# A change to a kernel

A Trainium2 kernel in Tile. Each change is traced through the code before it is run; then its result is given, and at the end why.

## The inputs

From the reference program:

~~~python
kernel_name = 'mk_recurrent_d2_jaxref_r8_923da4'
~~~

The reference program's inputs, by name, type and shape:

~~~text
L0_attn_x: float32 [16, 256, 128]
L0_attn_conv_w: float32 [128, 1, 4]
L0_attn_conv_b: float32 [128]
L0_attn_W_r: float32 [128, 128]
L0_attn_b_r: float32 [128]
L0_attn_W_i: float32 [128, 128]
L0_attn_b_i: float32 [128]
L0_attn_log_a: float32 [128]
L0_attn_W_out: float32 [128, 128]
L0_attn_gamma: float32 [128]
L0_ffn_ln1_g: float32 [128]
L0_ffn_ln1_b: float32 [128]
L0_ffn_w_qkv: float32 [128, 384]
L0_ffn_b_qkv: float32 [384]
L0_ffn_w_o: float32 [128, 128]
L0_ffn_b_o: float32 [128]
L0_ffn_ln2_g: float32 [128]
L0_ffn_ln2_b: float32 [128]
L0_ffn_gate_w: float32 [128, 8]
L0_ffn_gate_b: float32 [8]
L0_ffn_W1: float32 [8, 128, 512]
L0_ffn_b1: float32 [8, 512]
L0_ffn_W2: float32 [8, 512, 128]
L0_ffn_b2: float32 [8, 128]
L1_attn_qkv_w: float32 [384, 128]
L1_attn_q_norm_w: float32 [8]
L1_attn_q_norm_b: float32 [8]
L1_attn_k_norm_w: float32 [8]
L1_attn_k_norm_b: float32 [8]
L1_attn_proj_w: float32 [128, 128]
L1_attn_proj_b: float32 [128]
L1_ffn_w_gate: float32 [352, 128]
L1_ffn_w_up: float32 [352, 128]
L1_ffn_w_down: float32 [128, 352]
~~~

## The kernel

This version passes the check below. Parts that the changes do not touch are left out, as marked.

~~~python
from contextlib import ExitStack
import numpy as np
import concourse.bass as bass
import concourse.tile as tile
from concourse import mybir
from concourse._compat import with_exitstack
from concourse.masks import make_identity
F32 = mybir.dt.float32
F32R = mybir.dt.float32r
U32 = mybir.dt.uint32
AF = mybir.ActivationFunctionType
ALU = mybir.AluOpType
AX = mybir.AxisListType
P = 128
D = 128
B = 16
L = 256
NTOK = B * L
TB = 512
NBLK = NTOK // TB
NT = TB // P
NS = TB // L
H = 16
DK = D // H
E = 8
DFF = 512
NFC = DFF // P
I1 = 352
# ... lines 29 to 32 left out
V_QNW, V_QNB, V_KNW, V_KNB, V_BV = 14, 15, 16, 17, 18
V_B1 = 19
V_B2 = V_B1 + E * NFC
NV = V_B2 + E
R_GAMMA, R_BO, R_PB, R_GB, R_IOTA = 0, 128, 256, 384, 392
NR = 400
W_R, W_I, W_OUT, W_QKV, W_O, W_QKV1, W_P1, W_GATE = 0, 128, 256, 384, 768, 896, 1280, 1408
NW = 1416
KS, KST = 24, 26
@with_exitstack
def recurrent_block_kernel(
# ... lines 44 to 51 left out
    wgu: bass.AP,
    wdn: bass.AP,
    out: bass.AP,
):
    nc = tc.nc
    cp = ctx.enter_context(tc.tile_pool(name="cp", bufs=1))
    p1 = ctx.enter_context(tc.tile_pool(name="p1", bufs=1))
    p2 = ctx.enter_context(tc.tile_pool(name="p2", bufs=2))
    p3 = ctx.enter_context(tc.tile_pool(name="p3", bufs=3))
    sm = ctx.enter_context(tc.tile_pool(name="sm", bufs=3))
    dram = ctx.enter_context(tc.tile_pool(name="dram", bufs=1, space=bass.MemoryType.DRAM))
    psum = ctx.enter_context(tc.tile_pool(name="psum", bufs=8, space=bass.MemoryType.PSUM))
    def bank(name):
        return psum.tile([P, TB], F32, tag="bank", name=name)
    def tok(name, tag, pool=p1, bufs=None):
        return pool.tile([P, NT, D], F32, tag=tag, name=name, bufs=bufs)
    def tmp(name, dtype=F32):
        return p1.tile([P, TB], dtype, tag="tmp", name=name, bufs=13)
    def ttok(name):
        return tmp(name).rearrange("p (t d) -> p t d", t=NT)
    def load_x(i, name):
        xb = ttok(f"{name}{i}")
        nc.sync.dma_start(
            out=xb, in_=x[i * TB : (i + 1) * TB, :].rearrange("(t p) d -> p t d", p=P)
        )
        return xb
    xb0 = load_x(0, "xa")
# ... lines 79 to 83 left out
    row = cp.tile([P, NR], F32, name="row")
    nc.scalar.dma_start(out=row, in_=rows.partition_broadcast(P))
    ident = cp.tile([P, P], F32, name="ident")
    make_identity(nc, ident)
    identr = cp.tile([P, P], F32R, name="identr")
    nc.vector.tensor_copy(identr, ident)
    neghalf = cp.tile([P, 1], F32, name="neghalf")
    nc.gpsimd.memset(neghalf, -0.5)
    def v(c, n=1):
        return vec[:, c : c + n]
    def bc(ap, k):
        return ap.unsqueeze(2).to_broadcast([ap.shape[0], ap.shape[1], k])
    def bt(ap, k):
        return ap.unsqueeze(1).to_broadcast([ap.shape[0], k, ap.shape[1]])
    def pmul(dst, a, b):
        nc.gpsimd.tensor_tensor(dst, a, b, ALU.mult)
    def padd(dst, a, b):
        nc.gpsimd.tensor_tensor(dst, a, b, ALU.add)
    def psub(dst, a, b):
        nc.gpsimd.tensor_tensor(dst, a, b, ALU.subtract)
    def inv_sqrt(dst, src, mul, eps):
        nc.gpsimd.tensor_scalar(dst, src, mul, eps, ALU.mult, ALU.add)
        nc.gpsimd.tensor_tensor(dst, dst, neghalf.to_broadcast(list(dst.shape)), ALU.pow)
    def normalize(dst, src, eps, name):
        st = sm.tile([P, NT, 6], F32, tag="st", name=f"st_{name}")
        mv = sm.tile([P, NT, 2], F32, tag="mv", name=f"mv_{name}")
        rstd = sm.tile([P, NT], F32, tag="rstd", name=f"rstd_{name}")
        for t in range(NT):
            nc.vector.bn_stats(st[:, t, :], src[:, t, :])
# ... lines 113 to 122 stand in the diff
            nc.tensor.transpose(pt[:, t * P : (t + 1) * P], src[:, t, :], ident)
        return pt
    def fp4(src, n, name, parts=P, twice=False):
        nb = n // 16
        am = sm.tile([P, nb], F32, tag="q_am", name=f"am_{name}", bufs=2)[:parts]
        rs = sm.tile([P, nb], F32, tag="q_rs", name=f"rs_{name}", bufs=2)[:parts]
        y = p1.tile([P, n], F32, tag="q_y", name=f"y_{name}")[:parts]
        g = p1.tile([P, n], F32, tag="q_g", name=f"g_{name}")[:parts]
        def blocks(ap):
            return ap.rearrange("p (b k) -> p b k", k=16)
        nc.vector.tensor_reduce(am, blocks(src), AX.X, ALU.max, apply_absolute_value=True)
        nc.vector.tensor_scalar(am, am, 1.0 / 6.0, 2e-12 if twice else 1e-12, ALU.mult, ALU.max)
        nc.vector.tensor_scalar(rs, am, 1.0 + 2.0**-22, None, ALU.mult)
        nc.vector.reciprocal(rs, rs)
# ... lines 137 to 147 stand in the diff
    w2s = cp.tile([P, E, NFC, D], F32, name="w2s")
    def load_experts():
        for e in range(E):
            raw = p1.tile([P, DFF], F32, tag="hid", name=f"w1raw{e}", bufs=6)
            nc.sync.dma_start(out=raw, in_=w1[e])
            nc.vector.tensor_copy(w1h[:, e, :], raw)
            psub(w1l[:, e, :], raw, w1h[:, e, :].bitcast(F32))
            if e % 2:
                nc.sync.dma_start(
                    out=w2s[:, e - 1 : e + 1], in_=w2[e - 1 : e + 1].rearrange("e (c p) d -> p e c d", p=P)
                )
    la = cp.tile([P, 6], F32, name="la")
    z = v(V_LOGA)
    nc.scalar.activation(la[:, 0:1], z, AF.Abs)
    nc.scalar.activation(la[:, 0:1], la[:, 0:1], AF.Exp, scale=-1.0)
    nc.vector.tensor_scalar(la[:, 1:2], la[:, 0:1], 1.0, None, ALU.add)
    nc.vector.tensor_scalar(la[:, 2:3], la[:, 1:2], 1.0, None, ALU.subtract)
    nc.vector.tensor_sub(la[:, 2:3], la[:, 0:1], la[:, 2:3])
    nc.vector.reciprocal(la[:, 3:4], la[:, 1:2])
# ... lines 167 to 169 left out
    nc.vector.scalar_tensor_tensor(la[:, 5:6], z, 0.0, la[:, 4:5], ALU.min, ALU.subtract)
    c4 = cp.tile([P, 1], F32, name="c4")
    nc.vector.tensor_scalar(c4, la[:, 5:6], 4.0, None, ALU.mult)
    sv = cp.tile([P, 5], F32, name="sv")
    for k, (c, f) in enumerate(
        ((V_BR, 0.5), (V_BI, 0.5), (V_BQ, SCALE), (V_QNW, SCALE), (V_QNB, SCALE))
    ):
        nc.vector.tensor_scalar(sv[:, k : k + 1], v(c), f, None, ALU.mult)
    wq = wm[:, W_QKV : W_QKV + P]
    nc.vector.tensor_scalar(wq, wq, SCALE, None, ALU.mult)
    for ap in (row[:, R_GAMMA : R_GAMMA + D], row[:, R_PB : R_PB + D], wm[:, W_P1 : W_P1 + D]):
        nc.vector.tensor_scalar(ap, ap, 0.5, None, ALU.mult)
    bo = cp.tile([P, D], F32, name="bo")
    bvb = tmp("bvb")[:, :D]
    nc.vector.tensor_copy(bvb, v(V_BV).to_broadcast([P, D]))
    pbo = bank("pbo")
    nc.tensor.matmul(pbo[:, :D], bvb, wm[:, W_O : W_O + P], start=True, stop=True)
    nc.vector.tensor_tensor(bo, pbo[:, :D], row[:, R_BO : R_BO + D], ALU.add)
    wqk1 = wm[:, W_QKV1 : W_QKV1 + 2 * D].rearrange("p (h d) -> p h d", d=DK)
    wmu = sm.tile([P, 2 * H], F32, tag="wmu", name="wmu", bufs=1)
    nc.vector.tensor_reduce(wmu, wqk1, AX.X, ALU.add)
    nc.vector.tensor_scalar(wmu, wmu, 1.0 / DK, None, ALU.mult)
    nc.vector.tensor_tensor(wqk1, wqk1, bc(wmu, DK), ALU.subtract)
    wguT = cp.tile([P, 2 * I1], F32, name="wguT")
    wdT = cp.tile([P, 3, D], F32, name="wdT")
    CH = [(0, P), (P, P), (2 * P, I1 - 2 * P)]
    def load_gate():
# ... lines 197 to 203 stand in the diff
                    pt[:, n * 88 : (n + 1) * 88], wq[:, n * D : (n + 1) * D], ident[:88, :88]
                )
# ... lines 206 to 212 stand in the diff
            nc.scalar.copy(wdT[:kn, c, :], pt[:kn, c * P : (c + 1) * P])
    vxs = [cp.tile([P, NT, H * 24], F32, name=f"vx{k}") for k in range(2)]
    for vx in vxs:
        nc.gpsimd.memset(vx, 0.0)
        vxv = vx.rearrange("p t (n a c) -> p (t n) a c", a=3, c=16)
        nc.gpsimd.memset(vxv[:, :, 0::2, DK : DK + 1], 1.0)
    qds = [dram.tile([4, P, TB], F32, name=f"qd{k}") for k in range(4)]
    kds = [dram.tile([4, P, TB], F32, name=f"kd{k}") for k in range(4)]
    def fill_operands():
        one, zero = tmp("one")[: KST - KS, :], tmp("zero")[: 32 - KS, :]
        nc.gpsimd.memset(one, 1.0)
        nc.gpsimd.memset(zero, 0.0)
        for d, r, src in [(d, KS, zero) for d in qds + kds] + [(d, KS, one) for d in kds]:
# ... lines 226 to 232 stand in the diff
        pt = transposed(xn, f"x{i}")
        ptv = pt.rearrange("p (s l) -> p s l", s=NS)
        xpad = p1.tile([P, NS, L + 3], F32, tag="xpad", name=f"xpad{i}")
        nc.gpsimd.memset(xpad[:, :, 0:3], 0.0)
        nc.scalar.copy(xpad[:, :, 3:], ptv)
# ... lines 238 to 248 stand in the diff
            nc.tensor.matmul(pg, wm[:, w0 : w0 + P], xc, start=True, stop=True)
            gt = tmp(f"gate_{nm}{i}")
# ... lines 251 to 268 stand in the diff
                po[:, t, :], hs[:, t * P : (t + 1) * P], wm[:, W_OUT : W_OUT + P], start=True, stop=True
            )
        sq = ttok(f"sq{i}")
        ms = sm.tile([P, NT], F32, tag="ms", name=f"ms{i}")
# ... lines 273 to 278 stand in the diff
                s0[:, t, :],
                po[:, t, :],
                ms[:, t : t + 1],
                row[:, R_GAMMA : R_GAMMA + D],
# ... lines 283 to 289 stand in the diff
            ("Q", parts[0], qds[2 * lay + i % 2], (0, 0, 1)),
            ("K", parts[1], kds[2 * lay + i % 2], (0, 1, 0)),
        ):
# ... lines 293 to 313 stand in the diff
            nc.tensor.matmul(
                pq, wm[:, W_QKV + k * P : W_QKV + (k + 1) * P], hT, start=True, stop=True
            )
            hi = tmp(f"{nm}hi{i}", F32R)
            lo = tmp(f"{nm}lo{i}", F32R)
# ... lines 319 to 326 stand in the diff
                pv[:, t, :],
                hT[:, t * P : (t + 1) * P],
                wm[:, W_QKV + 2 * P : W_QKV + 3 * P],
                start=True,
                stop=True,
            )
        nc.scalar.copy(
# ... lines 334 to 341 stand in the diff
        nms = sm.tile([P, 2, 2, H], F32R, tag="nms", name=f"nms{nm_}", bufs=2)
        for qc in range(2):
            for jp in range(2):
                for g in range(4):
                    r = 32 * g
                    ps = bank(f"ps{nm_}{qc}{jp}{g}").rearrange("p (j k) -> p j k", j=2)
                    for jj in range(2):
                        j = 2 * jp + jj
                        nc.tensor.matmul(
                            ps[:, jj, :],
                            QA[r : r + KS, j, qc * P : (qc + 1) * P],
                            KA[r : r + KS, j, :],
                            start=True,
                            stop=True,
                        )
                    h = 8 * jp + g
# ... lines 358 to 368 stand in the diff
                pn[:, qc * P : (qc + 1) * P], nms[:, qc].rearrange("p a h -> p (a h)"), identr
            )
        nmT = sm.tile([32, L], F32R, tag="nmT", name=f"nmT{nm_}", bufs=2)
        nc.scalar.copy(nmT, pn.bitcast(F32))
        nd = dram.tile([2, 4, 4, L], F32, tag="nd", name=f"nd{nm_}", bufs=3)
        nc.sync.dma_start(out=nd.rearrange("a j g t -> (a j g) t"), in_=nmT.bitcast(F32))
        for a in range(2):
# ... lines 376 to 419 stand in the diff
                nc.tensor.transpose(pq[:, c, b, :], oTs[:, b, c * P : (c + 1) * P], ident)
        pqv = pq.rearrange("p c b (h m) -> p (c b h) m", m=16)
        rd = sm.tile([P, 2 * H], F32, tag="rd", name=f"rd{nm_}", bufs=2)
        nc.vector.reciprocal(rd, pqv[:, :, DK])
        nc.vector.tensor_tensor(
            ons[lay, i][:, 2 * s : 2 * s + 2, :].rearrange("p t (h d) -> p (t h) d", d=DK),
            pqv[:, :, :DK],
# ... lines 427 to 438 stand in the diff
            nc.tensor.matmul(
                po[:, t, :], oT[:, t * P : (t + 1) * P], wm[:, w0 : w0 + P], start=True, stop=True
# ... lines 441 to 464 stand in the diff
        psub(hl, h2T, hh.bitcast(F32))
        pl = bank(f"pl{i}")[:, : NT * E].rearrange("p (t e) -> p t e", t=NT)
        for t in range(NT):
            nc.tensor.matmul(
                pl[:, t, :], h2T[:, t * P : (t + 1) * P], wm[:, W_GATE : W_GATE + E], start=True, stop=True
# ... lines 470 to 549 stand in the diff
            pq = bank(f"pqkv{i}_{t}")[:, : 3 * D]
            nc.tensor.matmul(
                pq, xnT[:, t * P : (t + 1) * P], wm[:, W_QKV1 : W_QKV1 + 3 * D], start=True, stop=True
            )
            nc.scalar.copy(qk[:, t, :], pq[:, : 2 * D])
            nc.scalar.copy(
# ... lines 556 to 569 stand in the diff
                AX.X,
# ... lines 571 to 606 stand in the diff
            hh = p1.tile([P, 2, I1], F32, tag="hh", name=f"hh{i}_{t2}")
            for tt in range(2):
                t = 2 * t2 + tt
                pu = [bank(f"pu{i}_{t}{a}")[:, :I1] for a in range(2)]
                for a in range(2):
                    nc.tensor.matmul(
                        pu[a],
                        xqT[:, t * P : (t + 1) * P],
                        wguT[:, a * I1 : (a + 1) * I1],
                        start=True,
# ... lines 617 to 626 stand in the diff
                hqT = p1.tile([P, 3, P], F32, tag="hqT", name=f"hqT{i}_{t}", bufs=2)
                for c, (k0, kn) in enumerate(CH):
# ... lines 629 to 713 stand in the diff
    n = {k: np.asarray(a) for k, a in inputs.items()}
    l0 = {k[8:]: a for k, a in n.items() if k.startswith("L0_attn_")}
    f0 = {k[7:]: a for k, a in n.items() if k.startswith("L0_ffn_")}
    l1 = {k[8:]: a for k, a in n.items() if k.startswith("L1_attn_")}
    f1 = {k[7:]: a for k, a in n.items() if k.startswith("L1_ffn_")}
    shape = l0["x"].shape
    def col(a):
        return a.reshape(-1, 1)
    vecs = np.concatenate(
        [
            l0["conv_w"].reshape(D, 4),
            col(l0["conv_b"]),
            col(l0["b_r"]),
            col(l0["b_i"]),
            col(l0["log_a"]),
            col(f0["ln1_g"]),
            col(f0["ln1_b"]),
            col(f0["b_qkv"][:D]),
            col(f0["b_qkv"][D : 2 * D]),
# ... lines 733 to 738 left out
            col(f0["b_qkv"][2 * D :]),
            f0["b1"].reshape(E * NFC, P).T,
# ... lines 741 to 744 left out
    rows = np.concatenate(
        [l0["gamma"], f0["b_o"], l1["proj_b"], f0["gate_b"], np.arange(E, dtype=np.float32)]
# ... lines 747 to 760 left out
    arrays = {
        "x": l0["x"].reshape(NTOK, D),
# ... lines 763 to 767 left out
        "wgu": np.concatenate([f1["w_gate"], f1["w_up"]], axis=0),
        "wdn": f1["w_down"],
# ... lines 770 to 772 left out
    args = [nc.dram_tensor(k, a.shape, F32, kind="ExternalInput").ap() for k, a in arrays.items()]
    args.append(nc.dram_tensor("out_x", (NTOK, D), F32, kind="ExternalOutput").ap())
# ... lines 775 to 778 left out
~~~

## The check

Each version is built for the chip and then run in the instruction-level simulator with its race detector on. The run must end, and the outputs must be finite and agree with the reference within bounds. A version can fail by a data race, a semaphore race, a deadlock, NaN or inf, wrong values, a read of memory that it has not written, or a refusal by the build. The simulator fills memory that was never written with NaN and refuses most reads of bytes that still belong to an earlier tile. Tile gives a tile its slot at its first write; tiles of one tag take their slots in the order in which the code first writes them, while other ready work may be reordered; a deadlock over slots is found when the kernel is built.

## Change 1, to the kernel above

~~~diff
--- before.py
+++ after.py
@@ -113,10 +113,12 @@
         for t in range(NT):
             nc.vector.bn_aggr(mv[:, t, :], st[:, t, :])
         inv_sqrt(rstd, mv[:, :, 1], 1.0, eps)
+        yield 0.0, 3.8
         for t in range(NT):
             nc.vector.tensor_scalar(
                 dst[:, t, :], src[:, t, :], mv[:, t, 0:1], rstd[:, t : t + 1], ALU.subtract, ALU.mult
             )
+        yield 0.0, 1.8
     def transposed(src, name):
         pt = bank(f"pt_{name}")
         for t in range(NT):
@@ -137,11 +139,13 @@
         if twice:
             nc.vector.tensor_scalar(am, am, 0.5, None, ALU.mult)
         pmul(blocks(y), blocks(src), bc(rs, 16))
+        yield 0.0, 2.0 + n / 300
         nc.vector.tensor_scalar(g.bitcast(U32), y.bitcast(U32), EXPO, None, ALU.bitwise_and)
         nc.vector.tensor_scalar(g, g, 1.0, 1.5 * 2.0**22, ALU.max, ALU.mult)
         padd(y, y, g)
         psub(y, y, g)
         pmul(blocks(y), blocks(y), bc(am, 16))
+        yield 0.0, 1.5 + n / 120
         return y
     w1h = cp.tile([P, E, DFF], F32R, name="w1h")
     w1l = cp.tile([P, E, DFF], F32R, name="w1l")
@@ -197,7 +201,7 @@
         raw_gu = p1.tile([P, 2, 4, D], F32, tag="qk", name="raw_gu")[:88]
         nc.sync.dma_start(out=raw_gu, in_=wgu.rearrange("(a n p) k -> p a n k", p=88, a=2))
         for a in range(2):
-            wq = fp4(raw_gu[:, a].rearrange("p n k -> p (n k)"), 4 * D, f"wgu{a}", parts=88)
+            wq = yield from fp4(raw_gu[:, a].rearrange("p n k -> p (n k)"), 4 * D, f"wgu{a}", parts=88)
             pt = bank(f"ptw{a}")
             for n in range(4):
                 nc.tensor.transpose(
@@ -206,7 +210,7 @@
             nc.scalar.copy(wguT[:, a * I1 : (a + 1) * I1], pt[:, :I1])
         raw_d = p1.tile([P, I1], F32, tag="qk", name="raw_d")
         nc.sync.dma_start(out=raw_d, in_=wdn)
-        wq = fp4(raw_d, I1, "wdn")
+        wq = yield from fp4(raw_d, I1, "wdn")
         pt = bank("ptwd")
         for c, (k0, kn) in enumerate(CH):
             nc.tensor.transpose(pt[:kn, c * P : (c + 1) * P], wq[:, k0 : k0 + kn], ident)
@@ -226,7 +230,11 @@
             nc.scalar.dma_start(
                 out=d.rearrange("j (g r) t -> r (j g) t", g=4)[r : r + src.shape[0]], in_=bt(src, 16)
             )
-    xns, s0s, x2s, x1s, xn1s, s1s = {}, {}, {}, {}, {}, {}
+    done = {}
+    clock = [0.0]
+    def tell(*key, after=0.0):
+        done[key] = clock[0] + after
+    xns, s0s, x2s, x1s, xn1s, s1s, g1s = {}, {}, {}, {}, {}, {}, {}
     ops, ons = {}, {}
     def recurrence(i):
         xn = xns.pop(i)
@@ -238,11 +246,12 @@
         xc = tmp(f"xc{i}")
         xcv = xc.rearrange("p (s l) -> p s l", s=NS)
         nc.scalar.activation(xcv, ptv, AF.Identity, bias=v(V_CONVB), scale=v(V_CONVW + 3))
+        yield 0.45, 2.0
         for j in range(2, -1, -1):
             nc.vector.scalar_tensor_tensor(
                 xcv, xpad[:, :, j : j + L], v(V_CONVW + j), xcv, ALU.mult, ALU.add
             )
-        yield 1.0
+        yield 0.0, 2.5
         gates = []
         for k, (w0, nm) in enumerate(((W_R, "r"), (W_I, "i"))):
             pg = bank(f"pg{nm}{i}")
@@ -251,18 +260,21 @@
             nc.scalar.activation(gt, pg, AF.Tanh, bias=sv[:, k : k + 1], scale=0.5)
             gates.append(gt)
         a, inp = gates
+        nc.scalar.activation(a, a, AF.Exp, bias=c4, scale=c4)
+        yield 1.8, 4.5
         nc.vector.scalar_tensor_tensor(inp, inp, 1.0, xc, ALU.add, ALU.mult)
-        nc.scalar.activation(a, a, AF.Exp, bias=c4, scale=c4)
         bs = tmp(f"bs{i}")
         nc.vector.scalar_tensor_tensor(bs, a, -1.0, a, ALU.mult, ALU.mult)
         nc.vector.tensor_scalar(bs, bs, 1.0, 0.0, ALU.add, ALU.max)
+        yield 0.0, 2.5
         nc.scalar.activation(bs, bs, AF.Sqrt, scale=0.25)
         pmul(bs, bs, inp)
-        yield 1.0
+        yield 0.0, 4.0
         hs = tmp(f"hs{i}")
         for s in range(NS):
             sl = slice(s * L, (s + 1) * L)
             nc.vector.tensor_tensor_scan(hs[:, sl], a[:, sl], bs[:, sl], 0.0, ALU.mult, ALU.add)
+        yield 0.0, 1.5
         po = bank(f"pout{i}").rearrange("p (t d) -> p t d", t=NT)
         for t in range(NT):
             nc.tensor.matmul(
@@ -273,6 +285,7 @@
         for t in range(NT):
             nc.scalar.activation(sq[:, t, :], po[:, t, :], AF.Square, accum_out=ms[:, t : t + 1])
         inv_sqrt(ms, ms, 1.0 / D, 1e-6)
+        yield 0.9, 4.5
         s0 = s0s[i] = tok(f"s0{i}", "s0")
         for t in range(NT):
             nc.vector.scalar_tensor_tensor(
@@ -283,7 +296,7 @@
                 ALU.mult,
                 ALU.mult,
             )
-        yield 1.0
+        tell("s0", i)
     def gather(key, parts):
         lay, i = key
         for nm, (hi, lo), d, order in (
@@ -293,21 +306,25 @@
             dv = d.rearrange("j (g r) t -> (j g) r t", g=4)
             for t, o in enumerate(order):
                 nc.sync.dma_start(out=dv[:, 8 * t : 8 * t + 8, :], in_=(hi, lo)[o].bitcast(F32))
-            for s in range(NS):
-                A = p1.tile([P, 4, L], F32R, tag=f"{nm}A", name=f"{nm}A{lay}_{i}_{s}", bufs=3)
-                nc.sync.dma_start(out=A.bitcast(F32), in_=d[:, :, s * L : (s + 1) * L].rearrange("j r t -> r j t"))
-                ops.setdefault((lay, i, s), []).append(A)
-        ons[key] = tok(f"on{lay}_{i}", "on", p2)
+        tell("qk", lay, i, after=8.0)
+    def load_operands(lay, i, s):
+        for nm, ds in (("Q", qds), ("K", kds)):
+            A = p1.tile([P, 4, L], F32R, tag=f"{nm}A", name=f"{nm}A{lay}_{i}_{s}", bufs=3)
+            d = ds[2 * lay + i % 2][:, :, s * L : (s + 1) * L]
+            nc.sync.dma_start(out=A.bitcast(F32), in_=d.rearrange("j r t -> r j t"))
+            ops.setdefault((lay, i, s), []).append(A)
+        tell("ops", lay, i, s, after=6.0)
     def prepare_0(i):
         xb = load_x(i, "xa") if i else xb0
+        yield 0.0, 4.0
         xn = xns[i] = tok(f"xn{i}", "xn", p2)
-        normalize(xn, xb, 1e-5, f"a{i}")
+        yield from normalize(xn, xb, 1e-5, f"a{i}")
         hp = ttok(f"hp{i}")
-        normalize(hp, xn, 1e-5, f"b{i}")
+        yield from normalize(hp, xn, 1e-5, f"b{i}")
         pt = transposed(hp, f"h{i}")
         hT = tmp(f"hT{i}")
         nc.scalar.activation(hT, pt, AF.Identity, bias=v(V_LN1B), scale=v(V_LN1G))
-        yield 1.0
+        yield 0.45, 2.0
         parts = []
         for k, (nm, b) in enumerate((("q", sv[:, 2:3]), ("k", v(V_BK)))):
             pq = bank(f"p{nm}{i}")
@@ -319,8 +336,9 @@
             nc.scalar.activation(hi, pq, AF.Identity, bias=b)
             nc.vector.scalar_tensor_tensor(lo, pq, b, hi.bitcast(F32), ALU.add, ALU.subtract)
             parts.append((hi, lo))
+            yield 0.9, 1.0
         gather((0, i), parts)
-        yield 1.0
+        yield ("v", 0, i - 1)
         pv = bank(f"pv{i}").rearrange("p (t d) -> p t d", t=NT)
         for t in range(NT):
             nc.tensor.matmul(
@@ -334,8 +352,9 @@
             vxs[0].rearrange("p t (n a c) -> p (t n) a c", a=3, c=16)[:, :, 0::2, :DK],
             pv.rearrange("p t (n a d) -> p (t n) a d", a=2, d=DK),
         )
-        yield 1.0
+        yield 0.9, 1.0
     def largest(lay, i, s):
+        yield ("ops", lay, i, s)
         nm_ = f"{lay}_{i}_{s}"
         QA, KA = ops[lay, i, s]
         nm = sm.tile([P, 2, H], F32, tag="nm", name=f"nm{nm_}", bufs=2)
@@ -358,11 +377,12 @@
                     nc.vector.tensor_reduce(
                         nm[:, qc, h : h + 5 : 4], ps, AX.X, ALU.max, negate=True
                     )
-                    yield 1.0
+                    yield 0.23, S_PACE
             nc.vector.tensor_copy(nms[:, qc, 0, :], nm[:, qc, :])
             nc.vector.tensor_tensor(
                 nms[:, qc, 1, :], nm[:, qc, :], nms[:, qc, 0, :].bitcast(F32), ALU.subtract
             )
+        yield 0.0, 1.0
         pn = bank(f"pn{nm_}").bitcast(F32R)[:32, :L]
         for qc in range(2):
             nc.tensor.transpose(
@@ -376,44 +396,55 @@
             nc.sync.dma_start(
                 out=QA.bitcast(F32)[KS + a : P : 32, :, :], in_=nd[a].rearrange("j g t -> g j t")
             )
-        yield 1.0
+        tell("m", lay, i, s, after=7.0)
+        yield 0.2, 0.0
     def weigh(lay, i, s):
+        yield ("m", lay, i, s)
         nm_ = f"{lay}_{i}_{s}"
         QA, KA = ops.pop((lay, i, s))
         vx = vxs[lay]
+        if s == 0:
+            ons[lay, i] = tok(f"on{lay}_{i}", "on", p2)
         po = bank(f"po{nm_}").rearrange("p (b q) -> p b q", b=2)
+        ee = {}
+        def weights(h):
+            j, r = h // 4, 32 * (h % 4)
+            ps = bank(f"pst{nm_}{h}").rearrange("p (c q) -> p c q", c=2)
+            for kc in range(2):
+                nc.tensor.matmul(
+                    ps[:, kc, :],
+                    KA[r : r + KST, j, kc * P : (kc + 1) * P],
+                    QA[r : r + KST, j, :],
+                    start=True,
+                    stop=True,
+                )
+            ee[h] = p1.tile([P, 2, L], F32, tag="ee", name=f"ee{nm_}{h}", bufs=6)
+            nc.scalar.activation(ee[h], ps, AF.Exp)
+        def sums(b, jj, kc):
+            for gg in range(4):
+                h = 8 * b + 2 * gg + jj
+                c = 48 * (h // 2) + 16 * jj
+                nc.tensor.matmul(
+                    po[32 * gg : 32 * gg + 32, b, :],
+                    vx[:, 2 * s + kc, c : c + 32],
+                    ee[h][:, kc, :],
+                    start=(jj == 0 and kc == 0),
+                    stop=(jj == 1 and kc == 1),
+                )
         for b in range(2):
             for jj in range(2):
-                ee = {}
                 for gg in range(4):
-                    h = 8 * b + 2 * gg + jj
-                    j, r = h // 4, 32 * (h % 4)
-                    ps = bank(f"pst{nm_}{h}").rearrange("p (c q) -> p c q", c=2)
-                    for kc in range(2):
-                        nc.tensor.matmul(
-                            ps[:, kc, :],
-                            KA[r : r + KST, j, kc * P : (kc + 1) * P],
-                            QA[r : r + KST, j, :],
-                            start=True,
-                            stop=True,
-                        )
-                    ee[gg] = p1.tile([P, 2, L], F32, tag="ee", name=f"ee{nm_}{h}", bufs=6)
-                    nc.scalar.activation(ee[gg], ps, AF.Exp)
-                    yield 1.0
+                    weights(8 * b + 2 * gg + jj)
+                    yield 0.23, W_PACE
                 for kc in range(2):
-                    for gg in range(4):
-                        h = 8 * b + 2 * gg + jj
-                        c = 48 * (h // 2) + 16 * jj
-                        nc.tensor.matmul(
-                            po[32 * gg : 32 * gg + 32, b, :],
-                            vx[:, 2 * s + kc, c : c + 32],
-                            ee[gg][:, kc, :],
-                            start=(jj == 0 and kc == 0),
-                            stop=(jj == 1 and kc == 1),
-                        )
-                yield 1.0
+                    sums(b, jj, kc)
+                    yield 0.5, 0.5
+        tell("w", lay, i, s)
+        if s:
+            tell("v", lay, i)
         oTs = p1.tile([P, 2, L], F32, tag="oTs", name=f"oTs{nm_}")
         nc.scalar.copy(oTs, po)
+        yield 0.0, 1.3
         pq = bank(f"pqn{nm_}").rearrange("p (c b m) -> p c b m", c=2, b=2)
         for c in range(2):
             for b in range(2):
@@ -427,12 +458,14 @@
             bc(rd, DK),
             ALU.mult,
         )
-        yield 1.0
+        tell("on", lay, i, s, after=2.0)
+        yield 0.45, 0.0
     def project(lay, i):
         on = ons.pop((lay, i))
         pt = transposed(on, f"o{lay}_{i}")
         oT = tmp(f"oT{lay}_{i}")
         nc.scalar.copy(oT, pt)
+        yield 0.45, 1.7
         po = bank(f"pwo{lay}_{i}").rearrange("p (t d) -> p t d", t=NT)
         w0 = (W_O, W_P1)[lay]
         for t in range(NT):
@@ -441,24 +474,32 @@
             )
         return po
     def finish_0(i):
-        xn = xns[i]
         x2 = x2s[i] = tok(f"x2{i}", "x2", p2)
-        padd(x2, xn, bt(bo, NT))
-        po = project(0, i)
+        padd(x2, xns[i], bt(bo, NT))
+        po = yield from project(0, i)
         nc.vector.tensor_tensor(x2, po, x2, ALU.add)
-        yield 1.0
+        tell("x2", i, after=2.0)
+        yield 0.9, 0.0
     def finish_1(i):
-        s1 = s1s[i] = ttok(f"s1{i}")
-        po = project(1, i)
+        s1 = ttok(f"s1{i}")
+        po = yield from project(1, i)
         nc.vector.tensor_tensor(s1, po, bt(row[:, R_PB : R_PB + D], NT), ALU.add)
-        yield 1.0
-    def gate_experts(i):
+        yield 0.9, 0.0
+        yield ("g1", i)
+        g1 = g1s.pop(i)
+        pmul(g1, g1, s1)
+        padd(g1, g1, x1s.pop(i))
+        nc.sync.dma_start(
+            out=out[i * TB : (i + 1) * TB, :].rearrange("(t p) d -> p t d", p=P), in_=g1
+        )
+    def experts(i):
         x2 = x2s.pop(i)
         hp = ttok(f"h2p{i}")
-        normalize(hp, x2, 1e-5, f"c{i}")
+        yield from normalize(hp, x2, 1e-5, f"c{i}")
         pt = transposed(hp, f"h2{i}")
         h2T = tmp(f"h2T{i}")
         nc.scalar.activation(h2T, pt, AF.Identity, bias=v(V_LN2B), scale=v(V_LN2G))
+        yield 0.45, 1.8
         hh = p1.tile([P, TB], F32R, tag="h2h", name=f"h2h{i}")
         hl = p1.tile([P, TB], F32R, tag="h2l", name=f"h2l{i}")
         nc.vector.tensor_copy(hh, h2T)
@@ -470,80 +511,99 @@
             )
         lg = sm.tile([P, NT, E], F32, tag="lg", name=f"lg{i}")
         nc.vector.tensor_tensor(lg, pl, bt(row[:, R_GB : R_GB + E], NT), ALU.add)
-        m8 = sm.tile([P, NT, 8], F32, tag="m8", name=f"m8{i}")
-        i8 = sm.tile([P, NT, 8], U32, tag="i8", name=f"i8{i}")
-        for t in range(NT):
-            nc.vector.max(m8[:, t, :], lg[:, t, :])
-            nc.vector.max_index(i8[:, t, :], m8[:, t, :], lg[:, t, :])
-        top = sm.tile([P, 2, NT], F32, tag="top", name=f"top{i}")
-        nc.vector.tensor_copy(top.rearrange("p k t -> p t k"), i8[:, :, 0:2])
-        gw = sm.tile([P, 2, NT], F32, tag="gw", name=f"gw{i}")
-        e2 = sm.tile([P, NT], F32, tag="e2", name=f"e2{i}")
-        nc.vector.tensor_tensor(e2, m8[:, :, 1], m8[:, :, 0], ALU.subtract)
-        nc.scalar.activation(e2, e2, AF.Exp)
-        nc.vector.tensor_scalar(gw[:, 1, :], e2, 1.0, None, ALU.add)
-        nc.vector.reciprocal(gw[:, 0, :], gw[:, 1, :])
-        nc.vector.tensor_tensor(gw[:, 1, :], gw[:, 0, :], e2, ALU.mult)
-        ew = sm.tile([P, 2, NT, E], F32, tag="ew", name=f"ew{i}")
-        for k in range(2):
-            nc.vector.tensor_tensor(
-                ew[:, k], bt(row[:, R_IOTA : R_IOTA + E], NT), bc(top[:, k, :], E), ALU.is_equal
-            )
-            nc.vector.tensor_tensor(ew[:, k], ew[:, k], bc(gw[:, k, :], E), ALU.mult)
-        nc.vector.tensor_tensor(ew[:, 0], ew[:, 0], ew[:, 1], ALU.add)
-        pe = bank(f"pe{i}")
-        for t in range(NT):
-            nc.tensor.transpose(pe[:E, t * P : (t + 1) * P], ew[:, 0, t, :], ident)
-        ewT = sm.tile([E, TB], F32, tag="ewT", name=f"ewT{i}", bufs=1)
-        nc.scalar.copy(ewT, pe[:E, :])
+        yield 0.4, 2.5
         ed = dram.tile([E, TB], F32, tag="ed", name=f"ed{i}", bufs=2)
-        nc.sync.dma_start(out=ed, in_=ewT)
-        yield 1.0
+        def route():
+            m8 = sm.tile([P, NT, 8], F32, tag="m8", name=f"m8{i}")
+            i8 = sm.tile([P, NT, 8], U32, tag="i8", name=f"i8{i}")
+            for t in range(NT):
+                nc.vector.max(m8[:, t, :], lg[:, t, :])
+                nc.vector.max_index(i8[:, t, :], m8[:, t, :], lg[:, t, :])
+            top = sm.tile([P, 2, NT], F32, tag="top", name=f"top{i}")
+            nc.vector.tensor_copy(top.rearrange("p k t -> p t k"), i8[:, :, 0:2])
+            gw = sm.tile([P, 2, NT], F32, tag="gw", name=f"gw{i}")
+            e2 = sm.tile([P, NT], F32, tag="e2", name=f"e2{i}")
+            nc.vector.tensor_tensor(e2, m8[:, :, 1], m8[:, :, 0], ALU.subtract)
+            nc.scalar.activation(e2, e2, AF.Exp)
+            ew = sm.tile([P, 2, NT, E], F32, tag="ew", name=f"ew{i}")
+            for k in range(2):
+                nc.vector.tensor_tensor(
+                    ew[:, k], bt(row[:, R_IOTA : R_IOTA + E], NT), bc(top[:, k, :], E), ALU.is_equal
+                )
+            yield 0.0, 4.0
+            nc.vector.tensor_scalar(gw[:, 1, :], e2, 1.0, None, ALU.add)
+            nc.vector.reciprocal(gw[:, 0, :], gw[:, 1, :])
+            nc.vector.tensor_tensor(gw[:, 1, :], gw[:, 0, :], e2, ALU.mult)
+            for k in range(2):
+                nc.vector.tensor_tensor(ew[:, k], ew[:, k], bc(gw[:, k, :], E), ALU.mult)
+            nc.vector.tensor_tensor(ew[:, 0], ew[:, 0], ew[:, 1], ALU.add)
+            yield 0.0, 2.0
+            pe = bank(f"pe{i}")
+            for t in range(NT):
+                nc.tensor.transpose(pe[:E, t * P : (t + 1) * P], ew[:, 0, t, :], ident)
+            ewT = sm.tile([E, TB], F32, tag="ewT", name=f"ewT{i}", bufs=1)
+            nc.scalar.copy(ewT, pe[:E, :])
+            nc.sync.dma_start(out=ed, in_=ewT)
+            tell("ew", i)
+            yield 0.45, 0.0
+        spawn(route(), prio=1)
         acc = p1.tile([P, TB], F32, tag="acc", name=f"acc{i}")
-        for e in range(E):
-            ewB = p1.tile([P, TB], F32, tag="ewB", name=f"ewB{i}_{e}", bufs=2)
-            nc.sync.dma_start(out=ewB, in_=ed[e].partition_broadcast(P))
-            pm = bank(f"pm{i}_{e}")
-            hid = []
+        hid = {}
+        for e in range(E + 1):
             for fc in range(NFC):
-                ph = bank(f"ph{i}_{e}{fc}")
-                sl = slice(fc * P, (fc + 1) * P)
-                for k, (wp, hp_) in enumerate(((w1h, hh), (w1h, hl), (w1l, hh))):
-                    nc.tensor.matmul(ph, wp[:, e, sl], hp_, start=(k == 0), stop=(k == 2))
-                hid.append(p1.tile([P, TB], F32, tag="hid", name=f"hid{i}_{e}{fc}", bufs=6))
-                b1 = v(V_B1 + e * NFC + fc)
-                nc.scalar.activation(hid[fc], ph, AF.Relu, bias=b1)
-                yield 1.0
-            for fc in range(NFC):
+                if e < E:
+                    ph = bank(f"ph{i}_{e}{fc}")
+                    sl = slice(fc * P, (fc + 1) * P)
+                    for k, (wp, hp_) in enumerate(((w1h, hh), (w1l, hh), (w1h, hl))):
+                        nc.tensor.matmul(ph, wp[:, e, sl], hp_, start=(k == 0), stop=(k == 2))
+                    hid[e, fc] = p1.tile([P, TB], F32, tag="hid", name=f"hid{i}_{e}{fc}", bufs=6)
+                    nc.scalar.activation(hid[e, fc], ph, AF.Relu, bias=v(V_B1 + e * NFC + fc))
+                    yield 0.65, 0.65
+                f = e - 1
+                if f < 0:
+                    continue
+                if fc == 0:
+                    yield ("ew", i)
+                    ewB = p1.tile([P, TB], F32, tag="ewB", name=f"ewB{i}_{f}", bufs=2)
+                    nc.sync.dma_start(out=ewB, in_=ed[f].partition_broadcast(P))
+                    pm = bank(f"pm{i}_{f}")
                 nc.tensor.matmul(
-                    pm, w2s[:, e, fc, :], hid[fc], start=(fc == 0), stop=(fc == NFC - 1)
+                    pm, w2s[:, f, fc, :], hid.pop((f, fc)), start=(fc == 0), stop=(fc == NFC - 1)
                 )
-                yield 1.0
-            part = acc if e == 0 else tmp(f"part{i}_{e}")
-            nc.vector.scalar_tensor_tensor(part, pm, v(V_B2 + e), ewB, ALU.add, ALU.mult)
-            if e:
-                padd(acc, acc, part)
+                if fc == NFC - 1:
+                    part = acc if f == 0 else tmp(f"part{i}_{f}")
+                    nc.vector.scalar_tensor_tensor(part, pm, v(V_B2 + f), ewB, ALU.add, ALU.mult)
+                    if f:
+                        padd(acc, acc, part)
+                yield 0.87, 0.87
+        tell("moe", i, after=3.0)
+        yield ("s0", i)
+        spawn(add_gate(i, acc, x2), prio=1, after=3.0)
+    def add_gate(i, acc, x2):
+        xb = load_x(i, "xr")
         pt = bank(f"ptmoe{i}").rearrange("p (t d) -> p t d", t=NT)
         for t in range(NT):
             nc.tensor.transpose(pt[:, t, :], acc[:, t * P : (t + 1) * P], ident)
-        xb = load_x(i, "xr")
         g0 = ttok(f"g0{i}")
         th = ttok(f"th{i}")
         nc.vector.tensor_tensor(g0, pt, x2, ALU.add)
         nc.scalar.activation(th, g0, AF.Tanh, scale=0.5)
+        yield 0.45, 2.2
         nc.vector.scalar_tensor_tensor(g0, th, 1.0, g0, ALU.add, ALU.mult)
         pmul(g0, g0, s0s.pop(i))
         x1 = x1s[i] = tok(f"x1{i}", "x1", p2)
         padd(x1, g0, xb)
-        yield 1.0
+        tell("x1", i, after=4.0)
     def prepare_1(i):
         x1 = x1s[i]
         xn1 = xn1s[i] = tok(f"xn1{i}", "xn1")
-        normalize(xn1, x1, 1e-5, f"d{i}")
+        yield from normalize(xn1, x1, 1e-5, f"d{i}")
+        tell("xn1", i)
         pt = transposed(xn1, f"y{i}")
         xnT = tmp(f"xnT{i}")
         nc.scalar.copy(xnT, pt)
-        yield 1.0
+        yield 0.45, 1.8
+        yield ("v", 1, i - 1)
         qk = p1.tile([P, NT, 2 * D], F32, tag="qk", name=f"qk{i}")
         vx = vxs[1].rearrange("p t (n c) -> p t n c", c=48)
         for t in range(NT):
@@ -556,14 +616,18 @@
                 vx[:, t].rearrange("p n (a c) -> p n a c", a=3)[:, :, 0::2, :DK],
                 pq[:, 2 * D :].rearrange("p (n a d) -> p n a d", a=2, d=DK),
             )
-        yield 1.0
+            yield 0.66, 0.66
         nh = NT * 2 * H
         qkh = qk.rearrange("p t (h d) -> p (t h) d", d=DK)
         va = sm.tile([P, nh], F32, tag="va", name=f"va{i}", bufs=1)
+        sqs = []
         for t2 in range(2):
             sq = tmp(f"sqk{i}{t2}")
             half = qk[:, 2 * t2 : 2 * t2 + 2, :].rearrange("p t c -> p (t c)")
             pmul(sq, half, half)
+            sqs.append(sq)
+        yield 0.0, 3.5
+        for t2, sq in enumerate(sqs):
             nc.vector.tensor_reduce(
                 va[:, t2 * nh // 2 : (t2 + 1) * nh // 2],
                 sq.rearrange("p (h d) -> p h d", d=DK),
@@ -571,36 +635,37 @@
                 ALU.add,
             )
         nc.vector.tensor_scalar(va, va, 1.0 / DK, 1e-5, ALU.mult, ALU.add)
+        yield 0.0, 2.0
         nc.scalar.activation(va, va, AF.Sqrt)
+        yield 0.0, 2.5
         nc.vector.reciprocal(va, va)
         pmul(qkh, qkh, bc(va, DK))
-        yield 1.0
+        yield 0.0, 3.8
         qf, kf = tmp(f"qf{i}"), tmp(f"kf{i}")
         tl = {nm: tmp(f"{nm}1{i}", F32R) for nm in ("qhi", "qlo", "khi", "klo")}
         pt = transposed(qk[:, :, :D], f"q{i}")
         nc.scalar.activation(qf, pt, AF.Identity, bias=sv[:, 4:5], scale=sv[:, 3:4])
+        pt = transposed(qk[:, :, D:], f"k{i}")
+        nc.scalar.activation(kf, pt, AF.Identity, bias=v(V_KNB), scale=v(V_KNW))
+        yield 0.9, 2.5
         nc.vector.tensor_copy(tl["qhi"], qf)
         psub(tl["qlo"], qf, tl["qhi"].bitcast(F32))
-        pt = transposed(qk[:, :, D:], f"k{i}")
-        nc.scalar.activation(kf, pt, AF.Identity, bias=v(V_KNB), scale=v(V_KNW))
         km = sm.tile([P, NS], F32, tag="km", name=f"km{i}")
         nc.vector.tensor_reduce(km, kf.rearrange("p (s l) -> p s l", s=NS), AX.X, ALU.add)
         nc.vector.tensor_scalar(km, km, 1.0 / L, None, ALU.mult)
         for s in range(NS):
             sl = slice(s * L, (s + 1) * L)
-            m = km[:, s : s + 1]
-            nc.vector.tensor_scalar(kf[:, sl], kf[:, sl], m, None, ALU.subtract)
+            nc.vector.tensor_scalar(kf[:, sl], kf[:, sl], km[:, s : s + 1], None, ALU.subtract)
         nc.vector.tensor_copy(tl["khi"], kf)
         psub(tl["klo"], kf, tl["khi"].bitcast(F32))
         gather((1, i), ((tl["qhi"], tl["qlo"]), (tl["khi"], tl["klo"])))
-        yield 1.0
     def feed_forward(i):
         xn1 = xn1s.pop(i)
-        xq = fp4(xn1.rearrange("p t d -> p (t d)"), TB, f"x{i}")
-        yield 1.0
+        xq = yield from fp4(xn1.rearrange("p t d -> p (t d)"), TB, f"x{i}")
         pt = transposed(xq.rearrange("p (t d) -> p t d", t=NT), f"xq{i}")
         xqT = tmp(f"xqT{i}")
         nc.scalar.copy(xqT, pt)
+        yield 0.45, 1.8
         g1 = g1s[i] = tok(f"g1{i}", "g1")
         pd = bank(f"pd{i}").rearrange("p (t d) -> p t d", t=NT)
         for t2 in range(NT // 2):
@@ -617,10 +682,11 @@
                         stop=True,
                     )
                 nc.scalar.activation(hh[:, tt, :], pu[0], AF.Tanh, scale=0.5)
+                yield 1.2, 1.5
                 nc.vector.scalar_tensor_tensor(hh[:, tt, :], hh[:, tt, :], 1.0, pu[0], ALU.add, ALU.mult)
                 nc.vector.tensor_tensor(hh[:, tt, :], hh[:, tt, :], pu[1], ALU.mult)
-                yield 1.0
-            hq = fp4(hh.rearrange("p t f -> p (t f)"), 2 * I1, f"h{i}_{t2}", twice=True)
+                yield 0.0, 1.0
+            hq = yield from fp4(hh.rearrange("p t f -> p (t f)"), 2 * I1, f"h{i}_{t2}", twice=True)
             for tt in range(2):
                 t = 2 * t2 + tt
                 pt = bank(f"pth{i}_{t}")[:, : 3 * P].rearrange("p (c q) -> p c q", c=3)
@@ -629,85 +695,84 @@
                     nc.tensor.transpose(pt[:kn, c, :], hq[:, tt * I1 + k0 : tt * I1 + k0 + kn], ident)
                 nc.scalar.copy(hqT[:, 0:2, :], pt[:, 0:2, :])
                 nc.scalar.copy(hqT[: CH[2][1], 2, :], pt[: CH[2][1], 2, :])
+                yield 0.35, 1.6
                 for c, (k0, kn) in enumerate(CH):
                     nc.tensor.matmul(
                         pd[:, t, :], hqT[:kn, c, :], wdT[:kn, c, :], start=(c == 0), stop=(c == 2)
                     )
-                yield 1.0
+                yield 0.66, 0.0
         th = ttok(f"th1{i}")
         nc.scalar.activation(th, pd, AF.Tanh, scale=0.5)
+        yield 0.0, 1.2
         nc.vector.scalar_tensor_tensor(g1, th, 1.0, pd, ALU.add, ALU.mult)
-        yield 1.0
-    def output(i):
-        g1 = g1s.pop(i)
-        pmul(g1, g1, s1s.pop(i))
-        padd(g1, g1, x1s.pop(i))
-        nc.sync.dma_start(
-            out=out[i * TB : (i + 1) * TB, :].rearrange("(t p) d -> p t d", p=P), in_=g1
-        )
-        yield 1.0
-    g1s = {}
+        tell("g1", i, after=1.0)
+    tasks = []
+    def spawn(gen, prio=0, after=0.0, keys=(), then=None):
+        tasks.append([prio, clock[0] + after, gen, list(keys), then])
+    def run():
+        while tasks:
+            best = None
+            for t in tasks:
+                if any(k not in done for k in t[3]):
+                    continue
+                ready = max([t[1]] + [done[k] for k in t[3]])
+                key = (max(ready, clock[0]), -t[0], ready)
+                if best is None or key < best[0]:
+                    best = (key, t)
+            assert best is not None, [t[3] for t in tasks]
+            t = best[1]
+            clock[0] = best[0][0]
+            t[3] = []
+            try:
+                part = next(t[2])
+            except StopIteration:
+                tasks.remove(t)
+                if t[4]:
+                    tell(*t[4])
+                continue
+            if isinstance(part[0], str):
+                t[1], t[3] = clock[0], [part]
+            else:
+                t[1] = clock[0] + part[1]
+                clock[0] += part[0]
     def chain(*gens):
         for g in gens:
             yield from g
-    def merge(*lanes):
-        lanes = [[g, n, 0] for g, n in lanes]
-        while lanes:
-            lane = min(lanes, key=lambda a: (a[2] + 1) / a[1])
-            try:
-                next(lane[0])
-                lane[2] += 1
-            except StopIteration:
-                lanes.remove(lane)
-    def run(*gens):
-        for _ in chain(*gens):
-            pass
+    S_PACE = W_PACE = 1.0
+    tell("v", 0, -1)
+    tell("v", 1, -1)
+    units = []
+    for n in range(-1, NBLK + 2):
+        units += [(1, n - 2, s) for s in range(NS)] + [(0, n + 1, s) for s in range(NS)]
+    units = [u for u in units if 0 <= u[1] < NBLK]
+    spawn(chain(*(largest(*u) for u in units)))
+    spawn(chain(*(weigh(*u) for u in units)), prio=1)
+    def expert_lane():
+        for i in range(NBLK):
+            yield ("x2", i)
+            yield from experts(i)
+    spawn(expert_lane(), prio=-1)
+    def load_lane():
+        for n, u in enumerate(units):
+            yield ("qk", *u[:2])
+            if n >= 3:
+                yield ("w", *units[n - 3])
+            load_operands(*u)
+            yield 0.0, 0.0
+    spawn(load_lane(), prio=2)
+    def at(lay, i, s):
+        return [("m", lay, i, s)] if 0 <= i < NBLK else []
+    for i in range(NBLK):
+        spawn(prepare_0(i), prio=2, keys=at(0, i - 1, 0))
+        spawn(recurrence(i), prio=2, keys=[("x2", i)])
+        spawn(finish_0(i), prio=2, keys=[("on", 0, i, 0), ("on", 0, i, 1)])
+        spawn(prepare_1(i), prio=2, keys=[("x1", i)])
+        spawn(feed_forward(i), prio=2, keys=[("xn1", i), ("qk", 1, i), ("gate",)])
+        spawn(finish_1(i), prio=2, keys=[("on", 1, i, 0), ("on", 1, i, 1)])
     fill_operands()
-    run(prepare_0(0))
     load_experts()
-    load_gate()
-    def ok(i):
-        return 0 <= i < NBLK
-    def unit(k):
-        n, r = divmod(k, 4)
-        lay, i, s = ((1, n - 2, 0), (1, n - 2, 1), (0, n + 1, 0), (0, n + 1, 1))[r]
-        return (lay, i, s) if ok(i) else None
-    def some(gen, n):
-        for _ in range(n):
-            try:
-                next(gen)
-            except StopIteration:
-                return
-            yield
-    experts = {}
-    for k in range(-2, 4 * NBLK + 7):
-        lanes = []
-        u = unit(k - 1)
-        if u:
-            w = [weigh(*u)]
-            if u[2] == 1:
-                w.append((finish_0, finish_1)[u[0]](u[1]))
-                if u[0]:
-                    w.append(output(u[1]))
-            lanes.append((chain(*w), 22))
-        u = unit(k)
-        if u:
-            lanes.append((largest(*u), 17))
-        m, q = divmod(k - 1, 4)
-        if ok(m):
-            if q == 0:
-                experts[m] = gate_experts(m)
-            lanes.append((some(experts[m], 17), 17))
-        for gen, first, n in (
-            (prepare_0, -3, 3),
-            (recurrence, 2, 3),
-            (prepare_1, 7, 4),
-            (feed_forward, 8, 12),
-        ):
-            m, q = divmod(k - first, 4)
-            if ok(m) and q == 0 and not (gen is prepare_0 and m == 0):
-                lanes.append((gen(m), n))
-        merge(*lanes)
+    spawn(load_gate(), then=("gate",))
+    run()
 def kernel(**inputs):
     import concourse.bacc as bacc
     from concourse.bass_utils import run_bass_kernel_spmd
~~~

### Trace

1. The diff, in order.
- `normalize`, `fp4`, `load_gate` become generators with yields (tags st, mv, rstd, q_am, q_rs, q_y, q_g, qk).
- `done`, `clock`, `tell` are added.
- `recurrence` gets finer yields and an earlier Exp (tmp, bank, s0).
- `gather` only writes the DRAM buffers; `load_operands` fills QA/KA (bufs=3).
- `prepare_0` waits on ("v",0,i-1) before writing `vxs[0]`.
- `largest` and `weigh` wait on ops and m; `on` is allocated in `weigh`; `ee` is keyed by head.
- `project`, `finish_0` and `finish_1` yield, and `output` folds into `finish_1`.
- `experts` pipelines expert e with e-1 (hid bufs=6); `route` and `add_gate` are spawned.
- `prepare_1` and `feed_forward` are split.
- `run`/`spawn` replace `merge`.

2. Is every generator consumed? `normalize` is called four times, twice in `prepare_0` and once each in `experts` and `prepare_1`, all with `yield from`. All three printed kinds of `fp4` call, and both `project` calls, use it too. `load_gate()` goes through `spawn`. `fill_operands()` and `load_experts()` contain no yield and are called directly before `run()`. Nothing is silently skipped.

3. Does `run` interpret yields properly? `("v", 0, -1)` starts with a string, so it becomes a key; `tell("v", 0, -1)` stores the same tuple. Float pairs move the clock. Can keys form a cycle? `prepare_0(0)` has no key; it tells qk, load tells ops, `largest` tells m, `weigh` tells w/on, `finish_0` tells x2, which opens `experts(0)` and `recurrence(0)`. Those give s0 and x1, then `prepare_1(0)`, and so on. Unit n loads after w of n-3, an earlier unit. The graph is acyclic, so the assert does not fire.

4. DRAM operand buffers. The fill rows are written before `run()`, ahead of every load. A gather for i+2 overwrites `qds[2*lay+i%2]`; are block i's loads traced before it? In layer 0, `prepare_0(i+2)` has key ("m",0,i+1,0), which follows ops(0,i+1,0), and the single load lane has by then loaded (0,i,0) and (0,i,1). In layer 1 only x1(i+2) gates the gather. The expert lane needs 32*(0.65+0.87) = 48.6 us of clock per block at priority -1, so two further blocks pass after x1(i), while the load lane has priority 2. Timing gives that order, with wide slack, rather than a key.

5. vx is one buffer per layer. Old readers: `tell("v", lay, i)` comes after the last `sums` of s=1, and the new write waits for it. New readers: could `weigh(0,i,0)` read before the pv copy of block i is traced? When v is told, `prepare_0` is ready at priority 2 against 1, and pv plus copy sit in one step. `weigh` still has 1.3, then four `weights` yields, before its first `sums`. So the copy comes first. In layer 1 the copy precedes `gather`, so m cannot be told earlier.

6. QA/KA: three slots; unit 3 loads after w of unit 0, whose `weigh` holds the last reads. The rows KS+a are rewritten by the nd DMA inside `largest`, after the load in the trace. Order holds.

7. `hid`: at (e,fc), the new tile is written before hid(e-1,fc) is read; live tiles reach 4+1 = 5 of 6. At e=8 only reads remain. `ewB` is loaded after ("ew", i), hence after the write of `ed`. `ee`: four live of six, all read by `sums` before the next four.

8. The weigh accumulation: for each quadrant gg, start comes at jj=0, kc=0 and stop at jj=1, kc=1, as before. The b=1 start clears bits of the same bank and quadrant, but b=0 is complete and the data stay (the Trainium skill's PSUM page: only bits are cleared). The reordered w1l/hl products still run start to stop within one step.

9. xn has two slots. Is xn(i+2) written before `recurrence(i)` reads xn(i) in the trace? If so, a cycle could arise. From (0,3) on, the unit three before (0,i+1,0) is (0,i,1), so w(0,i,1) precedes the load, then 6 us plus about 17 for `largest`, 7 for m, 4 for x and 3.8 of statistics. For the early blocks: `weigh` of (0,0,1) ends roughly 70 us after `largest` starts; m(0,1,0) comes near 83, and xn(2) near 91, against a read near 78. Block 1 keeps about 15 us. The order holds, by timing.

10. s0 has one slot. Could `recurrence(1)` write s0(1) before `add_gate(0)` is traced? It is keyed only by x2(1), about 50 us after x2(0), while `experts(0)` needs more, so yes. The writes of s0(1) wait for the slot and hold pout1. Does `add_gate(0)` depend on them? It needs acc, x2(0), s0(0), one bank, an x1 slot and tmp slots; no tmp or `experts(0)` operand derives from s0(1). Other ready work may pass, so the wait ends. Similarly x2(2) may wait for x2(0), holding pwo2.

11. Bank count under that lead. Units (0,3) stand after (1,0), so the lead is bounded. Worst held: two pout, one pwo, po of `weigh`, pm, pd: six. Two remain for ph, ps, transposes or the pu pair; pu0 and pu1 have readers that need no further bank. Eight suffices, with nothing to spare.

12. tmp, 13 slots: `prepare_1` holds up to 6, `recurrence` about 4, xqT 1, s1 1. `prepare_0` can hold 5, but it normally runs right after m(0,i-1,0), apart from `prepare_1`'s peak. Over 13 would need several peaks at once. Not excluded exactly, but unlikely. mv/st/rstd: at most three normalizations overlap, bufs=3.

13. Other single slots: q_y is shared by `load_gate` and `feed_forward`, separated by ("gate",). Tag qk: raw_gu and raw_d are finished long before x1(0). acc(i+1) is first written after expert 0 of the next block, well past the 3 us of `add_gate`. xn1 is read at the start of `feed_forward`.

14. Weighing: no operand changes engine or memory in an illegal way, and no read loses its writer. The remaining danger is a slot cycle found at build (s0, x2, tmp, banks). The riskiest access is the s0 write, closed by `pmul(g0, g0, s0s.pop(i))` depending on nothing that derives from the next block's s0. A pass is forecast, with deadlock as the alternative.

Verdict before the run: it passes the check (chance of passing: 70 in 100).

### Result

The version passed the check.

## Why change 1 passed

A near version deadlocked:

~~~text
DeadlockException: Deadlock detected!
Tile x23_4389 (needed by I-4390, InstTensorTensor from kernel.py::101) is waiting for a slot of tag 'x2' of pool 'p2' (bufs=2); all of that tag's slots are held by x21_1709, x22_2575.
Tile QA1_0_1_2447 (needed by I-2448, InstDMACopy from kernel.py::311) is waiting for a slot of tag 'QA' of pool 'p1' (bufs=3); all of that tag's slots are held by QA0_3_0_2107, QA0_3_1_2109, QA1_0_0_2445.
Tile KA1_0_1_2454 (needed by I-2455, InstDMACopy from kernel.py::311) is waiting for a slot of tag 'KA' of pool 'p1' (bufs=3); all of that tag's slots are held by KA0_3_0_2114, KA0_3_1_2116, KA1_0_0_2452.
[cut]
~~~

From that version to this one (the hunks that bear on the fault; 2 others are left out):

~~~diff
--- before.py
+++ after.py
@@ -307,12 +307,12 @@
             for t, o in enumerate(order):
                 nc.sync.dma_start(out=dv[:, 8 * t : 8 * t + 8, :], in_=(hi, lo)[o].bitcast(F32))
-            for s in range(NS):
-                A = p1.tile([P, 4, L], F32R, tag=f"{nm}A", name=f"{nm}A{lay}_{i}_{s}", bufs=3)
-                nc.sync.dma_start(
-                    out=A.bitcast(F32), in_=d[:, :, s * L : (s + 1) * L].rearrange("j r t -> r j t")
-                )
-                ops.setdefault((lay, i, s), []).append(A)
-        ons[key] = tok(f"on{lay}_{i}", "on", p2)
-        tell("qk", lay, i, after=16.0)
+        tell("qk", lay, i, after=8.0)
+    def load_operands(lay, i, s):
+        for nm, ds in (("Q", qds), ("K", kds)):
+            A = p1.tile([P, 4, L], F32R, tag=f"{nm}A", name=f"{nm}A{lay}_{i}_{s}", bufs=3)
+            d = ds[2 * lay + i % 2][:, :, s * L : (s + 1) * L]
+            nc.sync.dma_start(out=A.bitcast(F32), in_=d.rearrange("j r t -> r j t"))
+            ops.setdefault((lay, i, s), []).append(A)
+        tell("ops", lay, i, s, after=6.0)
     def prepare_0(i):
         xb = load_x(i, "xa") if i else xb0
@@ -355,5 +355,5 @@
         yield 0.9, 1.0
     def largest(lay, i, s):
-        yield ("qk", lay, i)
+        yield ("ops", lay, i, s)
         nm_ = f"{lay}_{i}_{s}"
         QA, KA = ops[lay, i, s]
@@ -438,4 +440,5 @@
                     sums(b, jj, kc)
                     yield 0.5, 0.5
+        tell("w", lay, i, s)
         if s:
             tell("v", lay, i)
@@ -750,4 +753,12 @@
             yield from experts(i)
     spawn(expert_lane(), prio=-1)
+    def load_lane():
+        for n, u in enumerate(units):
+            yield ("qk", *u[:2])
+            if n >= 3:
+                yield ("w", *units[n - 3])
+            load_operands(*u)
+            yield 0.0, 0.0
+    spawn(load_lane(), prio=2)
     def at(lay, i, s):
         return [("m", lay, i, s)] if 0 <= i < NBLK else []
~~~

The weakest place was the three-slot tags `QA` and `KA`. The printed loops build a `units` list that contains, in this order, (0,2,0), (0,2,1), (1,0,0), (1,0,1), (0,3,0), (0,3,1). `load_lane` walks that list and calls `load_operands(*u)` only after `yield ("w", *units[n - 3])`, so each load is traced after the reads of the unit three places back.

The near version loaded both halves inside `gather`, in the order in which gathers were reached. Its message shows `QA0_3_0`, `QA0_3_1` and `QA1_0_0` holding all slots while `QA1_0_1` waits; KA is alike. Unit (1,0,1) is computed before (0,3,0), so the slots of `QA0_3_0` and `QA0_3_1` are held for later work. Likely that later work stood behind (1,0,1) through PSUM slot order; the message is cut there. The `x23` wait is likely a consequence.

The same loads stood in `gather` before the change. There the fixed schedule started `prepare_1(0)` at k=7 and `prepare_0(3)` at k=9, matching units 8 to 11. The deciding rule, first writes of one tag in code order, is the checker's stated one; the message confirms the full tags. Whether unit order without the `w` wait would suffice is not run.

On a chip. No chip run of this version is shown, and a pass in the simulator leaves that open.

The trace in hindsight. The forecast was right. Step 6, with step 3, decided it: loading follows w of three units back. It never named load order against use order as the risk.

Step 2, "All three printed kinds": four call sites are printed, `wgu{a}`, `wdn`, `x{i}` and `h{i}_{t2}`.

Step 4, "only x1(i+2) gates the gather" and "rather than a key": `prepare_1(i+2)` also runs `yield ("v", 1, i - 1)`, which there means v(1,i+1). That is told after `weigh(1,i+1,1)`, hence after block i's loads. A key closes it.

Steps 9 to 12 rest on estimates of times, banks and tmp slots. The build found no slot deadlock, which settles those doubts for this schedule only.

To carry over. When Tile code moves from a fixed interleaving to keyed tasks, check for each small tag that tiles are first written in the order in which their consumers run, and name the key that forces it.
